# A change to a kernel

A Trainium2 kernel in raw Bass. Each change is traced through the code before it is run; then its result is given, and at the end why.

## The inputs

From the reference program:

~~~python
kernel_name = 'mk_early_fusion_d2_tok_img768_r4_059a9d'
~~~

The reference program's inputs, by name, type and shape:

~~~text
x: float32 [16, 3, 128, 128]
txt: float32 [16, 32, 192]
L0_tok_patch_w: float32 [192, 3, 16, 16]
L0_tok_patch_b: float32 [192]
L0_tok_ln_g: float32 [192]
L0_tok_ln_b: float32 [192]
L0_tok_qkv_w: float32 [192, 576]
L0_tok_qkv_b: float32 [576]
L0_tok_proj_w: float32 [192, 192]
L0_tok_proj_b: float32 [192]
L0_tok_ff1_w: float32 [192, 768]
L0_tok_ff1_b: float32 [768]
L0_tok_ff2_w: float32 [768, 192]
L0_tok_ff2_b: float32 [192]
L0_attn_w_qkv: float32 [192, 576]
L0_attn_w_proj: float32 [192, 192]
L0_attn_b_proj: float32 [192]
L0_attn_temperature: float32 [12, 1, 1]
L0_ffn_W1: float32 [16, 192, 192]
L0_ffn_b1: float32 [16, 192]
L0_ffn_W2: float32 [16, 192, 192]
L0_ffn_b2: float32 [16, 192]
L0_ffn_Wg: float32 [16, 192]
L0_ffn_bg: float32 [16]
L1_attn_fc1_w: float32 [96, 192]
L1_attn_fc1_b: float32 [96]
L1_attn_convA_w: float32 [64, 96]
L1_attn_convA_b: float32 [64]
L1_attn_convB_w: float32 [96, 64]
L1_attn_convB_b: float32 [96]
L1_attn_qkv_w: float32 [288, 96]
L1_attn_qkv_b: float32 [288]
L1_attn_rpb: float32 [4, 9, 9]
L1_attn_proj_w: float32 [96, 96]
L1_attn_proj_b: float32 [96]
L1_attn_fc2_w: float32 [192, 96]
L1_attn_fc2_b: float32 [192]
L1_ffn_router_w: float32 [16, 192]
L1_ffn_router_b: float32 [16]
L1_ffn_corr_bias: float32 [16]
L1_ffn_gWg: float32 [16, 192, 96]
L1_ffn_gbg: float32 [16, 96]
L1_ffn_gWu: float32 [16, 192, 96]
L1_ffn_gbu: float32 [16, 96]
L1_ffn_gWd: float32 [16, 96, 192]
L1_ffn_gbd: float32 [16, 192]
L1_ffn_sWg: float32 [192, 192]
L1_ffn_sbg: float32 [192]
L1_ffn_sWu: float32 [192, 192]
L1_ffn_sbu: float32 [192]
L1_ffn_sWd: float32 [192, 192]
L1_ffn_sbd: float32 [192]
~~~

## The kernel

This version passes the check below. Parts that the changes do not touch are left out, as marked.

~~~python
import concourse.bass as bass
from concourse import mybir
from contextlib import ExitStack
import numpy as np
F32 = mybir.dt.float32
F32R = mybir.dt.float32r
U32 = mybir.dt.uint32
I32 = mybir.dt.int32
ALU = mybir.AluOpType
ACT = mybir.ActivationFunctionType
AX = mybir.AxisListType
ds = bass.ds
B = 16
NI, NT = 64, 32
NA = NI + NT
D = 192
# ... lines 17 to 19 left out
NH = 12
DH = D // NH
HB = NH // 4
TOK = B * NA
NTILE = TOK // 128
EARLY_TILES = 2 * NTILE // 3
E = 16
SORT_TILES = TOK // 128 + E - 1
# ... lines 28 to 30 left out
HID = 96
QR, QC = 8, 16
KR, KCOL = 10, 20
NKEY = KR * KCOL
HKEY = NKEY // 2
COLS = NA // QC
PAIRS = E // 2 + 1
# ... lines 38 to 55 left out
    def sb(self, name, shape, dt=F32):
        return self.ctx.enter_context(self.nc.sbuf_tensor(f"{self.tag}_{name}", shape, dt))
    def sem(self, name):
        return self.whole.enter_context(self.nc.semaphore(f"{self.tag}_{name}"))
def norm_stats(nc, dve, mv, st, n):
    sv = st[:, 0:6 * n].rearrange("p (n s) -> p n s", s=6)
    mean, var, dif = mv[:, 0:n], mv[:, n:2 * n], mv[:, 2 * n:3 * n]
    dve.drain()
    nc.vector.tensor_tensor(mean, sv[:, :, 1], sv[:, :, 4], ALU.add)
    nc.vector.tensor_tensor(dif, sv[:, :, 1], sv[:, :, 4], ALU.subtract)
    nc.vector.tensor_tensor(var, sv[:, :, 2], sv[:, :, 5], ALU.add)
    dve.drain()
    nc.vector.tensor_scalar(mean, mean, 0.5, None, ALU.mult)
    nc.vector.tensor_scalar(var, var, 1.0 / D, EPS, ALU.mult, ALU.add)
    nc.vector.tensor_tensor(dif, dif, dif, ALU.mult)
    dve.drain()
    return nc.vector.scalar_tensor_tensor(var, dif, 0.25, var, ALU.mult, ALU.add)
# ... lines 73 to 75 left out
def add_rows(nc, W, dve, parts, H, rows):
    for rows_in, rows_due, part in parts:
        dve.wait_ge(rows_in, rows_due)
        cols = slice(D * part.start, D * part.stop)
# ... lines 80 to 83 left out
def embed(nc, W, ps, args, x0T):
    with ExitStack() as ctx:
        S = Scope(W, ctx, "em")
# ... lines 87 to 90 left out
        st = S.sb("st", [128, 6])
        mv = [S.sb(f"mv{p}", [128, 2]) for p in range(2)]
# ... lines 93 to 95 left out
        patched, var_ready, rstd_ready, x0_ready, turned, x0T_ready, ff_loaded, ff_high = map(
# ... lines 97 to 109 left out
                W["sem"]["b"], 16)
# ... lines 111 to 113 left out
            pe.wait_ge(W["sem"]["embed"], W["count"]["embed"])
# ... lines 115 to 131 left out
        def _(pool):
            def step(s, p):
                pool.wait_ge(var_ready, s + 1)
                nc.gpsimd.tensor_tensor(rs[p][:, :], mv[p][:, 1:2], W["mhalf"][:, 0:1], ALU.pow).then_inc(rstd_ready, 1)
# ... lines 136 to 144 left out
        def _(dve):
            def step(s, p):
# ... lines 147 to 151 left out
                if within(s - 1, n):
                    q = 1 - p
                    dve.wait_ge(rstd_ready, s)
                    wait(dve, turned, s - 2)
# ... lines 156 to 163 left out
                if within(s, n):
                    nc.vector.tensor_scalar(mv[p][:, 1:2], mv[p][:, 1:2], EPS, None, ALU.add).then_inc(var_ready, 1)
                if within(s - 1, n):
                    nc.vector.tensor_tensor(x0[q][:, :], x0[q][:, :], W["lnbpe"][:, :], ALU.add).then_inc(x0_ready, 1)
            dve.wait_ge(W["sem"]["embed"], W["count"]["embed"])
# ... lines 169 to 172 left out
        def _(act):
            def step(s, p):
                act.wait_ge(turned, s + 1)
# ... lines 176 to 180 left out
            for m in SPLIT_FF:
                nc.scalar.copy(W[m + "_high"][:, :], whole[m][:, :]).then_inc(ff_high, 1)
            steady(act, step, n, 2, n)
def feed_forward(nc, W, ps, nth, xin, out, res, h96=None):
    with ExitStack() as ctx:
        S = Scope(W, ctx, f"f{nth}")
        N = B * NI // 2
        T = B * NI
# ... lines 189 to 195 left out
        def due(eng, m, value):
# ... lines 197 to 199 left out
        def _(pe):
            pe.wait_ge(W["sem"]["ff"], W["count"]["ff"])
# ... lines 202 to 229 left out
            if h96 is not None:
                for b in range(0, B, 2):
                    i = b // 2
                    due(pe, "out_ready", 2 if b < B // 2 else 4)
                    wait(pe, W["h_ready"], i - 3)
# ... lines 235 to 239 left out
                    mm.then_inc(W["h_turned"], 1)
# ... lines 241 to 245 left out
        def _(act):
            for c in range(2):
                nc.scalar.copy(by_halves(x_high[c][:, :]), x_chunk(c)).then_inc(sems["x_high"], 1)
            for i in range(2 * KC):
                c, f = i // KC, i % KC
                due(act, "hidden", i + 1)
                due(act, "g_split", i + 1 - RING)
                nc.scalar.activation(g[i % RING][:, :], ps[:, i % 4, :], ACT.Gelu_apprx_tanh,
# ... lines 254 to 259 stand in the diff
                due(dve, "x_high", c + 1)
                nc.vector.tensor_tensor(by_halves(x_low[c][:, :]), x_chunk(c), by_halves(x_high[c][:, :].bitcast(F32)),
                                        ALU.subtract).then_inc(sems["x_split"], 1)
            for i in range(2 * KC):
                c, f = i // KC, i % KC
                due(dve, "g_high", i + 1)
# ... lines 266 to 268 left out
            for c in range(2):
                for m in range(2):
                    due(dve, "summed", 2 * c + m + 1)
                    src = ps[0:HALF, 4 + 2 * c + m, :]
                    at = slice(m * T + c * N, m * T + c * N + N)
                    if res is None:
                        nc.vector.tensor_scalar(out[0:HALF, at], src, W["ff2b"][:, m:m + 1], None,
                                                ALU.add).then_inc(sems["out_ready"], 1)
                    else:
# ... lines 278 to 287 stand in the diff
    TI = B * NI
    with ExitStack() as ctx:
        S = Scope(W, ctx, tag)
        xb = [S.sb(f"xb{p}", [HALF + 1, 2 * T]) for p in range(2)]
        qs = [S.sb(f"qs{p}", [128, 2 * T]) for p in range(2)]
        ks = S.sb("ks", [HALF, 2 * T])
        kd = [S.sb(f"kd{p}", [128, NH * T]) for p in range(2)]
# ... lines 295 to 301 left out
        (xb_ready, q_done, keys_done, qkv_done, q_ready, k_ready, kd_ready, v_ready, scored, masked, shifted, exp_done, p_turned,
         pT_ready, weighed, on_ready, o_turned, oT_ready, projected, added) = map(S.sem, [
# ... lines 304 to 306 left out
        if full:
            xn_ready, x_turned, stored = map(
                S.sem, ["xn_ready", "x_turned", "stored"])
# ... lines 310 to 316 stand in the diff
        bq, bk, bo, bt = 4, 5, 6, 7
# ... lines 318 to 324 stand in the diff
            @block.sync
            def _(sp):
                def step(s, p):
                    sp.wait_ge(added, s + 1)
                    sp.dma_start(h_dram[ds(s * NA, NA), :], h96[:, ds(s * D, D)]).then_inc(stored, 16)
                steady(sp, step, B, 2, B)
# ... lines 331 to 339 stand in the diff
            def window(b, p):
                wait(pool, qkv_done, b - 1)
                for k in range(2):
                    cp = nc.gpsimd.tensor_copy(xb[p][0:HALF, T * k:T * k + T], yT[:, ds(k * TI + b * T, T)])
                cp.then_inc(xb_ready, 1)
            def spread_k(b, p):
                pool.wait_ge(k_ready, b + 1)
                nc.gpsimd.tensor_tensor(
                    kd[p][0:HALF, :].rearrange("r (g m n) -> r g m n", g=2, m=NH // 2),
                    ks[:, :].rearrange("r (g n) -> r g n", g=2)[:, :, None, :].broadcast_to([HALF, 2, NH // 2, T]),
                    W["own"][:, None, :, None].broadcast_to([HALF, 2, NH // 2, T]), ALU.mult).then_inc(kd_ready, 1)
            def step(s, p):
# ... lines 352 to 357 stand in the diff
            pe.wait_ge(ones_set, ones_due)
            pe.wait_ge(W["sem"][w], W["count"][w])
            def turn_x(b, p):
                wait(pe, k_ready, b)
                pe.wait_ge(xn_ready, b + 1)
# ... lines 363 to 366 left out
            def heads(p, at, bank):
                for g in range(2):
                    for k in range(2):
                        mm = nc.tensor.matmul(ps[0:HALF, bank, T * g:T * g + T],
                                              W["qk"][w][0:HALF + k, 2 * D * k + at + HALF * g:2 * D * k + at + HALF * (g + 1)],
# ... lines 372 to 394 left out
            def turn_p(b, p):
                pe.wait_ge(exp_done, b + 1)
                pe.wait_ge(masked, min(b + 2, n) if isinstance(b, int) else b + 2)
# ... lines 398 to 443 left out
        def _(act):
            act.wait_ge(ones_set, ones_due)
            def copy_q(b, p):
                act.wait_ge(q_done, b + 1)
                nc.scalar.copy(qs[p][0:HALF, :], ps[0:HALF, bq, 0:2 * T]).then_inc(q_ready, 1)
# ... lines 449 to 452 left out
            def copy_k(b, p):
                act.wait_ge(keys_done, b + 1)
                nc.scalar.copy(ks[:, :], ps[0:HALF, bk, 0:2 * T]).then_inc(k_ready, 1)
# ... lines 456 to 463 left out
            def copy_x(b, p):
                act.wait_ge(x_turned, b + 1)
                nc.scalar.copy(xb[p][0:HALF, :], ps[0:HALF, bk, XC:XC + 2 * T]).then_inc(xb_ready, 1)
            def copy_o(b, p):
                act.wait_ge(o_turned, b + 1)
                nc.scalar.copy(oT[0:HALF, :], ps[0:HALF, bt, 0:2 * T]).then_inc(oT_ready, 1)
            def step(s, p):
                for stage, lag in ((copy_v, 2), (copy_k, 1), (copy_q, 1), (copy_o, 4), (copy_pT, 3), (copy_x, 0),
                                   (exp, 2)):
                    if within(s - lag, n) and (full or stage is not copy_x):
                        stage(s - lag, (p + lag) % 2)
            steady(act, step, n + 4, 6, n)
        @block.vector
# ... lines 477 to 485 stand in the diff
                nc.vector.memset(qs[p][HALF:128, :], 0.0).then_inc(ones_set, 1)
            nc.vector.memset(oT[HALF:HALF + 1, :], 1.0).then_inc(ones_set, 1)
            if full:
                nc.vector.tensor_scalar(ntemp[:, :], W["temp"][:, :], -1.0, None, ALU.mult)
                dve.drain()
                for j in range(NH):
                    nc.vector.tensor_scalar(dm[:, T * j:T * j + T], W["ident"][0:T, 0:T], ntemp[:, j:j + 1], 1.0,
                                            ALU.mult, ALU.add)
                dve.wait_ge(rstd_ready, norm_due)
            def norm(b, p):
                wait(dve, x_turned, b - 1)
                nc.vector.tensor_scalar(xn[p][:, :], h96[:, ds(b * D, D)], mv[:, ds(b, 1)], rs[:, ds(b, 1)],
                                        ALU.subtract, ALU.mult).then_inc(xn_ready, 1)
            def mask(b, p):
                dve.wait_ge(scored, b + 1)
                if full:
                    nc.vector.tensor_tensor(p_[p][:, :].rearrange("t (c n) -> t c n", c=4), scores,
                                            dm[:, :].rearrange("t (c n) -> t c n", c=4), ALU.mult).then_inc(masked, 1)
# ... lines 504 to 520 left out
            def normalize(b, p):
# ... lines 522 to 525 left out
                nc.vector.tensor_tensor(on[:, :].rearrange("t (h d) -> t h d", h=NH), o[:, :, 0:DH],
                                        rec[:, :, None].broadcast_to([T, NH, DH]), ALU.mult).then_inc(on_ready, 1)
# ... lines 528 to 553 left out
def choose(nc, dve, top, at, values, n):
    for t in range(n):
        nc.vector.max(top[:, 8 * t:8 * t + 8], values[:, E * t:E * t + E])
    dve.drain()
    for t in range(n):
        nc.vector.max_index(at[:, 8 * t:8 * t + 8], top[:, 8 * t:8 * t + 8], values[:, E * t:E * t + E])
    dve.drain()
def route(nc, W, ps, H, h_dram, sorted_dram, xn_all, slot, owner):
    with ExitStack() as ctx:
        S = Scope(W, ctx, "rt")
        n = NTILE
        st, mv, rs = W["row_stats"], S.sb("mv", [128, 3 * n]), S.sb("rs", [128, n])
# ... lines 566 to 568 left out
        top, at = S.sb("top", [128, 8 * n]), S.sb("at", [128, 8 * n], U32)
# ... lines 570 to 578 left out
        before = S.sb("before", [1, SORT_TILES * E])
        ownf = S.sb("ownf", [1, SORT_TILES])
        (xn_ready, kept, turned, xT_ready, gated, oh_ready, counted,
         slot_ready, scattered, zeroed) = map(S.sem, [
             "xn_ready", "kept", "turned", "xT_ready", "gated",
             "oh_ready", "counted", "slot_ready", "scattered", "zeroed"])
        ones_set, ones_due = W["ones_set"], W["due"]("ones_set", 2)
        stat_done, rstd_ready, norm_due = W["stat_done"], W["rstd_ready"], W["due"]("norm", 1)
# ... lines 587 to 589 left out
        def _(sp):
# ... lines 591 to 593 left out
            sp.dma_start(sorted_dram.rearrange("(t p) d -> p t d", p=128),
                         W["zero"][:, None, :].broadcast_to([128, SORT_TILES, D])).then_inc(zeroed, 16)
        @block.gpsimd
        def _(pool):
            pool.wait_ge(stat_done, norm_due)
            nc.gpsimd.tensor_tensor(rs[:, :], mv[:, n:2 * n], W["mhalf"][:, 0:1].broadcast_to([128, n]),
                                    ALU.pow).then_inc(rstd_ready, 1)
            def step(s, p):
                pool.wait_ge(xn_ready, s + 1)
                nc.gpsimd.tensor_copy(xn_all[:, ds(s * D, D)], xn[p][:, :]).then_inc(kept, 1)
# ... lines 604 to 606 left out
            pool.wait_ge(kept, n)
# ... lines 608 to 613 left out
        def _(pe):
            pe.wait_ge(ones_set, ones_due)
            pe.wait_ge(W["sem"]["moe1"], W["count"]["moe1"])
            def step(s, p):
                if within(s, n):
                    pe.wait_ge(xn_ready, s + 1)
                    wait(pe, xT_ready, s - 1)
# ... lines 621 to 623 left out
                    mm.then_inc(turned, 1)
                if within(s - 1, n):
                    wait(pe, xT_ready, s)
# ... lines 627 to 629 left out
                    mm.then_inc(gated, 1)
# ... lines 631 to 635 left out
        def _(act):
            def step(s, p):
                act.wait_ge(turned, s + 1)
                wait(act, gated, s - 1)
                nc.scalar.copy(xT[p][0:HALF, :], ps[0:HALF, p, 0:256]).then_inc(xT_ready, 1)
            act.wait_ge(ones_set, ones_due)
            steady(act, step, n, 2, n)
        @block.vector
        def _(dve):
            for p in range(2):
                nc.vector.memset(xT[p][HALF:HALF + 1, :], 1.0).then_inc(ones_set, 1)
# ... lines 647 to 650 left out
            norm_stats(nc, dve, mv, st, n).then_inc(stat_done, 1)
# ... lines 652 to 654 left out
            def step(s, p):
                wait(dve, turned, s - 1)
                wait(dve, kept, s - 1)
                nc.vector.tensor_scalar(xn[p][:, :], H[:, ds(s * D, D)], mv[:, ds(s, 1)], rs[:, ds(s, 1)],
                                        ALU.subtract, ALU.mult).then_inc(xn_ready, 1)
            steady(dve, step, n, 2, n)
            dve.wait_ge(gated, n)
# ... lines 662 to 666 left out
            nc.vector.tensor_tensor(oh[:, :].rearrange("p (t e) -> p t e", t=n),
                                    W["iota"][:, None, 0:E].broadcast_to([128, n, E]),
                                    first[:, :, None].broadcast_to([128, n, E]), ALU.is_equal).then_inc(oh_ready, 1)
# ... lines 670 to 674 left out
            nc.vector.tensor_tensor(over[:, :].rearrange("p (e k) -> p e k", e=E),
                                    total[:, :, None].broadcast_to([128, E, n]),
                                    W["steps"][:, None, 0:n].broadcast_to([128, E, n]), ALU.is_gt)
            dve.drain()
            nc.vector.tensor_reduce(tiles[:, :], over[:, :].rearrange("p (e k) -> p e k", e=E), AX.X, ALU.add)
            dve.drain()
            nc.vector.tensor_copy(cnt[0][:, LEAD:], tiles[:, :])
# ... lines 682 to 705 stand in the diff
        n = SORT_TILES
        RING = 4
        xr = [S.sb(f"xr{r}", [128, D]) for r in range(RING)]
        xT = [S.sb(f"xT{p}", [HALF + 1, 256]) for p in range(2)]
# ... lines 710 to 714 left out
        (x_turned, xT_ready, up_done, g_ready, g_turned, gT_ready, down_done, y_ready) = map(S.sem, [
             "x_turned", "xT_ready", "up_done", "g_ready", "g_turned", "gT_ready", "down_done", "y_ready"])
        parts = [(S.sem("early_gathered"), 16 * EARLY_TILES, slice(0, EARLY_TILES)),
                 (S.sem("late_gathered"), 16 * (NTILE - EARLY_TILES), slice(EARLY_TILES, NTILE))]
        ones_set, ones_due = W["ones_set"], W["due"]("ones_set", 4)
# ... lines 720 to 739 left out
        def _(pe):
            pe.wait_ge(ones_set, ones_due)
            pe.wait_ge(W["sem"]["moe1"], W["count"]["moe1"])
# ... lines 743 to 746 left out
            def step(s, r):
# ... lines 748 to 758 left out
                if within(s - 1, n):
                    pe.wait_ge(xT_ready, s)
# ... lines 761 to 779 left out
        def _(act):
            act.wait_ge(ones_set, ones_due)
            def step(s, p):
                if within(s, n):
                    act.wait_ge(x_turned, s + 1)
                    nc.scalar.copy(xT[p][0:HALF, :], ps[0:HALF, p, 0:256]).then_inc(xT_ready, 1)
# ... lines 786 to 790 left out
        def _(dve):
            for x in xT + gT:
                nc.vector.memset(x[HALF:HALF + 1, :], 1.0).then_inc(ones_set, 1)
            dve.wait_ge(ones_set, ones_due)
# ... lines 795 to 814 left out
def squeeze(nc, W, ps, args, H, xsT, bias):
    with ExitStack() as ctx:
        S = Scope(W, ctx, "sq")
        n, N = NTILE, 512
        st, mv, rs = W["row_stats"], S.sb("mv", [128, 3 * n]), S.sb("rs", [128, n])
        xn = [S.sb(f"xn{p}", [128, D]) for p in range(2)]
        xnT = S.sb("xnT", [HALF, 2 * TOK])
# ... lines 822 to 825 left out
        (xn_ready, summed, turned, xnT_ready, fc_done, fc_ready, a_done, a_ready,
         b_done, b_ready) = map(S.sem, [
             "xn_ready", "summed", "turned", "xnT_ready", "fc_done", "fc_ready",
             "a_done", "a_ready", "b_done", "b_ready"])
        stat_done, rstd_ready, norm_due = W["stat_done"], W["rstd_ready"], W["due"]("norm", 1)
# ... lines 831 to 845 left out
            pool.wait_ge(W["sem"]["nat"], W["count"]["nat"])
# ... lines 847 to 857 left out
            pe.wait_ge(W["sem"]["nat"], W["count"]["nat"])
# ... lines 859 to 895 left out
            dve.wait_ge(W["sem"]["nat"], W["count"]["nat"])
# ... lines 897 to 921 left out
def neighborhood(nc, W, ps, args, xsT, bias, near_dram):
    with ExitStack() as ctx:
        S = Scope(W, ctx, "nb")
        N = 512
        qT = S.sb("qT", [128, TOK])
        kd = S.sb("kd", [128, NH2 * TOK])
# ... lines 928 to 947 left out
        ones_set, ones_due = W["ones_set"], W["due"]("ones_set", 4)
        block = ctx.enter_context(nc.Block())
        xs3 = xsT[0:HID + 1, :].rearrange("f (i j) -> f i j", i=B)
        q3 = qT[:, :].rearrange("f (i j) -> f i j", i=B)
        k4 = kd[:, :].rearrange("f (h i j) -> f h i j", h=NH2, i=B)
        scores = ps[:, 0:2, 0:2 * NKEY]
# ... lines 954 to 989 left out
        def _(pool):
            nc.gpsimd.memset(kd[:, :], 0.0).then_inc(ones_set, 1)
            pool.wait_ge(q_ready, TOK // N)
            def window(t, g):
# ... lines 994 to 1007 left out
        def _(pe):
            pe.wait_ge(W["sem"]["nat"], W["count"]["nat"])
# ... lines 1010 to 1016 left out
            pe.wait_ge(ones_set, ones_due)
# ... lines 1018 to 1057 left out
        def _(act):
# ... lines 1059 to 1061 left out
            act.wait_ge(ones_set, ones_due)
            def copy_o(t, g):
                act.wait_ge(weighed, t + 1)
                nc.scalar.copy(oT[:, :], ps[0:HID, bo, 0:128]).then_inc(oT_ready, 1)
            def copy_v(t, g):
# ... lines 1067 to 1069 left out
                for h in range(NH2):
                    at = HID * h + DH2 * h
# ... lines 1072 to 1075 left out
            def copy_pT(t, g):
                act.wait_ge(p_turned, 2 * t + 1)
                nc.scalar.copy(pT[:, 0:512], ps[0:HKEY, bt, :]).then_inc(pT_ready, 1)
# ... lines 1079 to 1088 left out
            def split_high(t, g):
                act.wait_ge(piece_loaded[g], 16 * (t - g) + 32)
                nc.scalar.copy(W["gu_high"][:, piece_columns("gu", t)], piece["gu"][g][:, :])
                nc.scalar.copy(dn_piece(t, 0), by_half(piece["dn"][g])).then_inc(high_ready, 1)
            run(act, [(copy_o, 4), (copy_v, 2), (copy_pT, 3), (bias_z, 4), (split_high, 2), (exp, 1)])
        @block.vector
        def _(dve):
            nc.vector.memset(zT[HID:HID + 1, :], 1.0).then_inc(ones_set, 1)
            for p in range(2):
                nc.vector.memset(v[p][:, :], 0.0).then_inc(ones_set, 1)
            dve.wait_ge(ones_set, ones_due)
# ... lines 1100 to 1107 left out
            def normalize(t, g):
# ... lines 1109 to 1112 left out
                nc.vector.tensor_tensor(p3, p3, rec[:, :, None].broadcast_to([128, NH2, NKEY]),
                                        ALU.mult).then_inc(p_ready, 1)
            def mask(t, g):
                dve.wait_ge(scored, t + 1)
                nc.vector.tensor_tensor(pr[g][:, :].rearrange("p (j n) -> p j n", j=2), scores,
# ... lines 1118 to 1121 left out
                wait(dve, stored[g], 8 * (t - g))
                nc.vector.tensor_copy(y[g][:, :], ps[:, by, 0:D]).then_inc(y_ready, 1)
            def biggest(t, g):
                dve.drain()
# ... lines 1126 to 1151 stand in the diff
        block = ctx.enter_context(nc.Block())
        @block.sync
        def _(sp):
            for rows_in, _, part in parts:
                sp.dma_start(add[:, :].rearrange("p (t d) -> p t d", t=n)[:, part, :],
                             near_dram.rearrange("(t p) d -> p t d", p=128)[:, part, :]).then_inc(rows_in, 16)
        @block.gpsimd
        def _(pool):
            pool.wait_ge(stat_done, norm_due)
            nc.gpsimd.tensor_tensor(rs[:, :], mv[:, n:2 * n], W["mhalf"][:, 0:1].broadcast_to([128, n]),
                                    ALU.pow).then_inc(rstd_ready, 1)
            def step(s, p):
                pool.wait_ge(xT_ready, s + 1)
                nc.gpsimd.tensor_copy(xnT[0:HALF, :].rearrange("f (k t) -> f k t", k=2)[:, :, ds(128 * s, 128)],
                                      xT[p][0:HALF, :].rearrange("f (k t) -> f k t", k=2)).then_inc(kept, 1)
            steady(pool, step, n, 2, n)
        @block.tensor
        def _(pe):
            pe.wait_ge(ones_set, ones_due)
            pe.wait_ge(W["sem"]["moe2"], W["count"]["moe2"])
            def step(s, p):
                if within(s, n):
                    pe.wait_ge(xn_ready, s + 1)
# ... lines 1175 to 1177 left out
                    mm.then_inc(turned, 1)
                if within(s - 1, n):
                    wait(pe, xT_ready, s)
# ... lines 1181 to 1183 left out
                    mm.then_inc(gated, 1)
            steady(pe, step, n + 1, 2, n)
        @block.scalar
        def _(act):
            act.wait_ge(ones_set, ones_due)
            def step(s, p):
                act.wait_ge(turned, s + 1)
                wait(act, gated, s - 1)
                wait(act, kept, s - 1)
                nc.scalar.copy(xT[p][0:HALF, :], ps[0:HALF, p, 0:256]).then_inc(xT_ready, 1)
            steady(act, step, n, 2, n)
            act.wait_ge(gated, n)
            nc.scalar.activation(sc[:, :], ps[:, 2, 0:n * E], ACT.Sigmoid).then_inc(sig_done, 1)
        @block.vector
        def _(dve):
            for p in range(2):
                nc.vector.memset(xT[p][HALF:HALF + 1, :], 1.0).then_inc(ones_set, 1)
            add_rows(nc, W, dve, parts, H, add)
            norm_stats(nc, dve, mv, st, n).then_inc(stat_done, 1)
            dve.wait_ge(rstd_ready, norm_due)
            def step(s, p):
                wait(dve, turned, s - 1)
# ... lines 1206 to 1267 stand in the diff
        WP = 4 * I2
        xb = [S.sb(f"xb{p}", [HALF + 1, 256], F32R) for p in range(2)]
        xlow = [S.sb(f"xlow{p}", [HALF + 1, 256], F32R) for p in range(2)]
        sg = [S.sb(f"sg{i}", [128, 2 * I2]) for i in range(P3)]
        hh = [S.sb(f"hh{i}", [128, 2 * (I2 + 1)]) for i in range(P3)]
# ... lines 1273 to 1278 stand in the diff
        ones_set, ones_due = W["ones_set"], W["due"]("ones_set", 4)
        block = ctx.enter_context(nc.Block())
        def out_parts(part):
            return ps[:, 6, 0:2 * D].rearrange("p (b q n) -> p b q n", q=2, n=HALF)[:, :, part, :]
# ... lines 1283 to 1285 left out
        def lagging(t, q, lag):
            if q >= lag:
                return t, q - lag
            if isinstance(t, int) and t == 0:
# ... lines 1290 to 1292 left out
        def _(sp):
            def tile(t, p):
                sp.wait_ge(y_ready, t + 1)
                sp.dma_start(out_dram[ds(128 * t, 128), :], y[p][:, :]).then_inc(stored[p], 16)
# ... lines 1297 to 1310 left out
        def _(pe):
            pe.wait_ge(ones_set, ones_due)
# ... lines 1313 to 1324 left out
            def turn(t, q):
# ... lines 1326 to 1330 left out
                mm.then_inc(turned, 1)
# ... lines 1332 to 1358 left out
        def _(act):
# ... lines 1360 to 1365 left out
            def copy_h(t, q):
                i = q % P3
                act.wait_ge(turned, PAIRS * t + q + 1)
                nc.scalar.copy(hT[i][:, :], ps[0:I2 + 1, 3 + i, 0:256]).then_inc(hT_ready, 1)
# ... lines 1370 to 1376 left out
        def _(dve):
            for p in range(2):
                for b, v in ((xb, W["ones"]), (xlow, W["zero"])):
# ... lines 1380 to 1385 stand in the diff
                nc.vector.tensor_tensor(hlow[i][:, :], ps[0:I2 + 1, 3 + i, 0:256], hT[i][:, :].bitcast(F32),
                                        ALU.subtract).then_inc(hlow_ready, 1)
            def weigh(t, q):
                i = q % P3
                dve.wait_ge(sg_ready, PAIRS * t + q + 1)
                for j in range(2):
                    o = (I2 + 1) * j
                    c = share[:, ds(t * 2 * PAIRS + 2 * q + j, 1)]
                    last = nc.vector.scalar_tensor_tensor(
                        hh[i][:, o:o + I2], sg[i][:, I2 * j:I2 * j + I2], c,
                        ps[:, i, 2 * I2 * j + I2:2 * I2 * (j + 1)], ALU.mult, ALU.mult)
                nc.vector.tensor_copy(hh[i][:, I2:2 * (I2 + 1):I2 + 1],
                                      share[:, ds(t * 2 * PAIRS + 2 * q, 2)]).then_inc(hh_ready, 1)
# ... lines 1399 to 1441 left out
def load(nc, W, args, groups, eng):
    for name, (_, _, g) in WEIGHTS.items():
        if g in groups:
            eng.dma_start(W[name][:, :], args[name]).then_inc(W["sem"][g], 16)
def build(nc, args):
    with ExitStack() as ctx:
# ... lines 1448 to 1450 left out
        W = {"nc": nc, "whole": ctx, **hold(("ident",), ctx)}
        S = Scope(W, ctx, "w")
# ... lines 1453 to 1455 left out
        W["sem"] = {g: S.sem("loaded_" + g) for g in groups if g != "ident"}
        W["count"] = {g: 16 * sum(x[2] == g for x in WEIGHTS.values()) for g in groups}
        W["count"]["b"] += 16
        W["sem"]["ident"] = W["sem"]["embed"]
        W["count"]["embed"] += W["count"]["ident"]
        ps = ctx.enter_context(nc.psum_tensor("ps", [128, 8, 512], F32))
        slot = S.sb("slot", [128, NTILE], U32)
        owner = S.sb("owner", [1, SORT_TILES], I32)
        W["row_stats"] = S.sb("row_stats", [128, 6 * NTILE])
        share = S.sb("share", [128, NTILE * 2 * PAIRS])
# ... lines 1466 to 1468 left out
        due = {"ones_set": 0, "norm": 0, "early_rows": 0, "late_rows": 0}
# ... lines 1470 to 1474 left out
        near_dram = nc.dram_tensor("near_rows", (TOK, D), F32, kind="Internal").ap()
        sorted_dram = nc.dram_tensor("sorted_rows", (SORT_TILES * 128, D), F32, kind="Internal").ap()
        done_dram = nc.dram_tensor("done_rows", (SORT_TILES * 128, D), F32, kind="Internal").ap()
        H = S.sb("H", [128, NTILE * D])
# ... lines 1479 to 1482 left out
        for m, w in SPLIT_FF.items():
            for part in ("_high", "_low"):
                W[m + part] = early.enter_context(nc.sbuf_tensor("w_" + m + part, list(w), F32R))
        W["ff_sems"] = {m: S.sem("ff_" + m) for m in FF_COUNTS}
        for m in ("h_turned", "h_ready"):
            W[m] = S.sem(m)
        for m in ("qk", "v", "proj"):
            W[m] = {w: W[f"{m}_{w}"] for w in "ab"}
# ... lines 1491 to 1496 stand in the diff
                with ExitStack() as start:
                    W.update(hold(("embed",), start))
                    W["lnbpe"] = Scope(W, start, "w").sb("lnbpe", [128, D])
                    with nc.Block() as block:
                        @block.sync
                        def _(sp):
                            load(nc, W, args, ("ident", "embed"), sp)
# ... lines 1504 to 1507 left out
                    embed(nc, W, ps, args, x0T)
# ... lines 1509 to 1512 left out
        with middle:
            M = Scope(W, middle, "m")
            xn_all = M.sb("xn_all", [128, NTILE * D])
            route(nc, W, ps, H, h_dram, sorted_dram, xn_all, slot, owner)
            experts_one(nc, W, ps, H, sorted_dram, done_dram, xn_all, slot, owner)
# ... lines 1518 to 1521 left out
        with ExitStack() as mid:
            M = Scope(W, mid, "s")
            xsT = M.sb("xsT", [HID + 1, TOK])
            bias = [[M.sb(f"bias{c}{g}", [128, NH2 * NKEY]) for g in range(2)] for c in range(3)]
# ... lines 1526 to 1533 stand in the diff
        o = np.zeros((HALF + 1, 2, w.shape[1]), f)
        o[:HALF] = w.reshape(2, HALF, -1).transpose(1, 0, 2)
        if bias is not None:
# ... lines 1537 to 1540 left out
    def rows(v, p=128):
        return np.broadcast_to(v, (p, v.shape[-1]))
# ... lines 1543 to 1618 left out
def kernel(**inputs):
# ... lines 1620 to 1623 left out
    args = {k: nc.dram_tensor("in_" + k, v.shape, F32, kind="ExternalInput").ap() for k, v in arrays.items()}
    args["out"] = nc.dram_tensor("out_rows", (TOK, D), F32, kind="ExternalOutput").ap()
# ... lines 1626 to 1628 left out
~~~

## The check

Each version is built for the chip and then run in the instruction-level simulator with its race detector on. The run must end, and the outputs must be finite and agree with the reference within bounds. A version can fail by a data race, a semaphore race, a deadlock, NaN or inf, wrong values, a read of memory that it has not written, or a refusal by the build. The simulator fills memory that was never written with NaN and refuses most reads of bytes that still belong to an earlier tile.

## Change 1, to the kernel above

~~~diff
--- before.py
+++ after.py
@@ -254,6 +254,11 @@
                                      bias=W["ff1b"][:, f:f + 1]).then_inc(sems["gelu_done"], 1)
                 due(act, "gelu_done", i + 1)
                 nc.scalar.copy(g_high[c][:, f * N:f * N + N], g[i % RING][:, :]).then_inc(sems["g_high"], 1)
+            if h96 is not None:
+                for i in range(B // 2):
+                    act.wait_ge(W["h_turned"], i + 1)
+                    nc.scalar.copy(h96[0:NI, 2 * D * i:2 * D * i + 2 * D],
+                                   ps[0:NI, i % 4, 0:2 * D]).then_inc(W["h_ready"], 1)
         @block.vector
         def _(dve):
             for c in range(2):
@@ -278,10 +283,11 @@
                         nc.vector.scalar_tensor_tensor(out[0:HALF, at], src, W["ff2b"][:, m:m + 1],
                                                        res[0:HALF, at], ALU.add, ALU.add).then_inc(sems["out_ready"], 1)
             if h96 is not None:
+                dve.wait_ge(W["sem"]["b"], W["count"]["b"])
                 for i in range(B // 2):
-                    dve.wait_ge(W["h_turned"], i + 1)
-                    nc.vector.tensor_copy(h96[0:NI, 2 * D * i:2 * D * i + 2 * D],
-                                          ps[0:NI, i % 4, 0:2 * D]).then_inc(W["h_ready"], 1)
+                    dve.wait_ge(W["h_ready"], i + 1)
+                    for b in (2 * i, 2 * i + 1):
+                        nc.vector.bn_stats(W["h_stats"][:, 6 * b:6 * b + 6], h96[:, b * D:b * D + D])
 def attention(nc, W, ps, tag, T, w, yT, x0T, x1T, h96, h_dram):
     full = h96 is not None
     n = B if full else B * NI // T
@@ -310,7 +316,6 @@
             dm = S.sb("dm", [T, NH * T])
             ntemp = S.sb("ntemp", [T, NH])
             xn = [S.sb(f"xn{p}", [T, D]) for p in range(2)]
-            st = S.sb("st", [T, 6 * B])
             mv = S.sb("mv", [T, 3 * B])
             rs = S.sb("rs", [T, B])
         scores = ps[0:T, 0:4, 0:HB * T]
@@ -318,7 +323,7 @@
         RC = 2 * T
         XC = 2 * NA
         VC = 2 * T
-        ones_set, ones_due = W["ones_set"], W["due"]("ones_set", 9)
+        ones_set, ones_due = W["ones_set"], W["due"]("ones_set", 7)
         stat_done, rstd_ready, norm_due = W["stat_done"], W["rstd_ready"], W["due"]("norm", int(full))
         block = ctx.enter_context(nc.Block())
         if full:
@@ -331,9 +336,11 @@
                 sp.wait_ge(stored, 16 * B)
         @block.gpsimd
         def _(pool):
-            for p in range(2):
-                nc.gpsimd.memset(kd[p][:, :], 0.0).then_inc(ones_set, 1)
+            def clear(p):
+                nc.gpsimd.memset(kd[p][:, :], 0.0)
             if full:
+                for p in range(2):
+                    clear(p)
                 pool.wait_ge(stat_done, norm_due)
                 nc.gpsimd.tensor_tensor(rs[:, :], mv[:, B:2 * B], W["mhalf"][0:T, 0:1].broadcast_to([T, B]),
                                         ALU.pow).then_inc(rstd_ready, 1)
@@ -352,6 +359,8 @@
                 for stage, lag in ((window, 0), (spread_k, 1)):
                     if within(s - lag, n) and (not full or stage is not window):
                         stage(s - lag, (p + lag) % 2)
+                        if stage is window and isinstance(s, int) and s < 2:
+                            clear(s)
             steady(pool, step, n + 1, 4, n)
         @block.tensor
         def _(pe):
@@ -477,9 +486,7 @@
         def _(dve):
             dve.wait_ge(W["sem"][w], W["count"][w])
             if full:
-                for b in range(B):
-                    nc.vector.bn_stats(st[:, 6 * b:6 * b + 6], h96[:, b * D:b * D + D])
-                norm_stats(nc, dve, mv, st, B).then_inc(stat_done, 1)
+                norm_stats(nc, dve, mv, W["h_stats"], B).then_inc(stat_done, 1)
             for p in range(2):
                 nc.vector.memset(xb[p][HALF:HALF + 1, :], 1.0).then_inc(ones_set, 1)
                 nc.vector.memset(v[p][:, :], 1.0).then_inc(ones_set, 1)
@@ -682,24 +689,26 @@
             dve.drain()
             ends = prefix_sum(nc, dve, cnt, LEAD, E, 1)[:, LEAD:]
             nc.vector.tensor_tensor(base[:, :], ends, tiles[:, :], ALU.subtract)
-            nc.vector.tensor_tensor(before[:, :].rearrange("p (j e) -> p j e", j=SORT_TILES),
-                                    ends[0:1, None, :].broadcast_to([1, SORT_TILES, E]),
-                                    W["iota"][0:1, 0:SORT_TILES, None].broadcast_to([1, SORT_TILES, E]), ALU.is_le)
             nc.vector.tensor_tensor(rank[:, :], ps[:, 3, 0:n * E], c[:, (LEAD - 1) * E:(LEAD + n - 1) * E], ALU.add)
             dve.drain()
             nc.vector.tensor_scalar(base[:, :], base[:, :], 128.0, None, ALU.mult)
-            nc.vector.tensor_reduce(ownf[:, :], before[:, :].rearrange("p (j e) -> p j e", j=SORT_TILES), AX.X,
-                                    ALU.add)
             dve.drain()
             r3 = rank[:, :].rearrange("p (t e) -> p t e", t=n)
             nc.vector.tensor_tensor(r3, r3, base[:, None, :].broadcast_to([128, n, E]), ALU.add)
-            nc.vector.tensor_scalar(owner[:, :], ownf[:, :], float(E - 1), float(2 * D), ALU.min, ALU.mult)
             dve.drain()
             nc.vector.tensor_tensor(rank[:, :], rank[:, :], oh[:, :], ALU.mult)
             dve.drain()
             nc.vector.tensor_reduce(posf[:, :], r3, AX.X, ALU.add)
             dve.drain()
             nc.vector.tensor_copy(slot[:, :], posf[:, :]).then_inc(slot_ready, 1)
+            nc.vector.tensor_tensor(before[:, :].rearrange("p (j e) -> p j e", j=SORT_TILES),
+                                    ends[0:1, None, :].broadcast_to([1, SORT_TILES, E]),
+                                    W["iota"][0:1, 0:SORT_TILES, None].broadcast_to([1, SORT_TILES, E]), ALU.is_le)
+            dve.drain()
+            nc.vector.tensor_reduce(ownf[:, :], before[:, :].rearrange("p (j e) -> p j e", j=SORT_TILES), AX.X,
+                                    ALU.add)
+            dve.drain()
+            nc.vector.tensor_scalar(owner[:, :], ownf[:, :], float(E - 1), float(2 * D), ALU.min, ALU.mult)
 def experts_one(nc, W, ps, H, sorted_dram, done_dram, xn_all, slot, owner):
     with ExitStack() as ctx:
         S = Scope(W, ctx, "e1")
@@ -1126,26 +1135,16 @@
                 nc.vector.tensor_reduce(nmax[g][:, :], pr[g][:, :].rearrange("p (h n) -> p h n", h=NH2), AX.X,
                                         ALU.max, negate=True).then_inc(shifted, 1)
             run(dve, [(copy_pT, 3), (normalize, 2), (mask, 1), (biggest, 1), (copy_y, 4)])
-def route_four(nc, W, ps, H, near_dram, xnT, share):
+def route_four(nc, W, ps, H, near_dram, xnT, sc, sig_done):
     with ExitStack() as ctx:
         S = Scope(W, ctx, "rf")
-        n, G = NTILE, 4
+        n = NTILE
         add = S.sb("add", [128, n * D])
         st, mv, rs = W["row_stats"], S.sb("mv", [128, 3 * n]), S.sb("rs", [128, n])
         xn = [S.sb(f"xn{p}", [128, D]) for p in range(2)]
         xT = [S.sb(f"xT{p}", [HALF + 1, 256]) for p in range(2)]
-        sc, sfc = S.sb("sc", [128, n * E]), S.sb("sfc", [128, n * E])
-        pair = S.sb("pair", [128, n * G * 6])
-        gs = S.sb("gs", [128, n * G])
-        ge, gt = S.sb("ge", [128, n * G * G]), S.sb("gt", [128, n * G * G])
-        gm = S.sb("gm", [128, n * G])
-        top, at = S.sb("top", [128, 8 * n]), S.sb("at", [128, 8 * n], U32)
-        atf = S.sb("atf", [128, 8 * n])
-        hit = S.sb("hit", [128, n * 4 * E])
-        sel = S.sb("sel", [128, n * E])
-        tot = S.sb("tot", [128, n])
-        (xn_ready, turned, xT_ready, gated, kept, sig_done) = map(S.sem, [
-            "xn_ready", "turned", "xT_ready", "gated", "kept", "sig_done"])
+        (xn_ready, turned, xT_ready, gated, kept) = map(S.sem, [
+            "xn_ready", "turned", "xT_ready", "gated", "kept"])
         parts = row_parts(W)
         ones_set, ones_due = W["ones_set"], W["due"]("ones_set", 2)
         stat_done, rstd_ready, norm_due = W["stat_done"], W["rstd_ready"], W["due"]("norm", 1)
@@ -1206,62 +1205,73 @@
                 nc.vector.tensor_scalar(xn[p][:, :], H[:, ds(s * D, D)], mv[:, ds(s, 1)], rs[:, ds(s, 1)],
                                         ALU.subtract, ALU.mult).then_inc(xn_ready, 1)
             steady(dve, step, n, 2, n)
-            dve.wait_ge(sig_done, 1)
-            dve.wait_ge(W["sem"]["moe2"], W["count"]["moe2"])
-            t3 = lambda x: x[:, :].rearrange("p (t e) -> p t e", t=n)
-            nc.vector.tensor_tensor(t3(sfc), t3(sc), W["corr"][:, None, :].broadcast_to([128, n, E]), ALU.add)
-            dve.drain()
-            s4 = sfc[:, :].rearrange("p (g e) -> p g e", e=4)
-            p6 = pair[:, :].rearrange("p (g e) -> p g e", e=6)
-            nc.vector.tensor_tensor(p6[:, :, 0:3], s4[:, :, 0:3], s4[:, :, 1:4], ALU.add)
-            nc.vector.tensor_tensor(p6[:, :, 3:5], s4[:, :, 0:2], s4[:, :, 2:4], ALU.add)
-            nc.vector.tensor_tensor(p6[:, :, 5:6], s4[:, :, 0:1], s4[:, :, 3:4], ALU.add)
-            dve.drain()
-            nc.vector.tensor_reduce(gs[:, :], p6, AX.X, ALU.max)
-            dve.drain()
-            mine = gs[:, :].rearrange("p (t g) -> p t g", g=G)[:, :, :, None].broadcast_to([128, n, G, G])
-            other = gs[:, :].rearrange("p (t g) -> p t g", g=G)[:, :, None, :].broadcast_to([128, n, G, G])
-            q4 = lambda x: x[:, :].rearrange("p (t g h) -> p t g h", g=G, h=G)
-            q3 = lambda x: x[:, :].rearrange("p (t g) -> p t g", g=G * G)
-            nc.vector.tensor_tensor(q4(ge), other, mine, ALU.is_ge)
-            nc.vector.tensor_tensor(q4(gt), other, mine, ALU.is_gt)
-            dve.drain()
-            nc.vector.tensor_tensor(q3(ge), q3(ge), W["earlier"][:, None, :].broadcast_to([128, n, G * G]), ALU.mult)
-            nc.vector.tensor_tensor(q3(gt), q3(gt), W["later"][:, None, :].broadcast_to([128, n, G * G]), ALU.mult)
-            dve.drain()
-            nc.vector.tensor_tensor(ge[:, :], ge[:, :], gt[:, :], ALU.add)
-            dve.drain()
-            nc.vector.tensor_reduce(gm[:, :], ge[:, :].rearrange("p (g h) -> p g h", h=G), AX.X, ALU.add)
-            dve.drain()
-            nc.vector.tensor_scalar(gm[:, :], gm[:, :], 1.5, None, ALU.is_lt)
-            dve.drain()
-            nc.vector.tensor_tensor(s4, s4, gm[:, :, None].broadcast_to([128, n * G, 4]), ALU.mult)
-            dve.drain()
-            choose(nc, dve, top, at, sfc, n)
-            nc.vector.tensor_copy(atf[:, :], at[:, :])
-            dve.drain()
-            h4 = hit[:, :].rearrange("p (t k e) -> p t k e", t=n, k=4)
-            nc.vector.tensor_tensor(
-                h4, W["iota"][:, None, None, 0:E].broadcast_to([128, n, 4, E]),
-                atf[:, :].rearrange("p (t k) -> p t k", t=n)[:, :, 0:4, None].broadcast_to([128, n, 4, E]),
-                ALU.is_equal)
-            dve.drain()
-            nc.vector.tensor_reduce(t3(sel), hit[:, :].rearrange("p (t k e) -> p t e k", t=n, k=4), AX.X, ALU.add)
-            dve.drain()
-            nc.vector.tensor_tensor(sel[:, :], sel[:, :], sc[:, :], ALU.mult)
-            dve.drain()
-            nc.vector.tensor_reduce(tot[:, :], t3(sel), AX.X, ALU.add)
-            dve.drain()
-            nc.vector.tensor_scalar(tot[:, :], tot[:, :], 1e-20, None, ALU.add)
-            dve.drain()
-            nc.vector.reciprocal(tot[:, :], tot[:, :])
-            dve.drain()
-            nc.vector.tensor_tensor(t3(sel), t3(sel), tot[:, :, None].broadcast_to([128, n, E]), ALU.mult)
-            dve.drain()
-            s18 = share[:, :].rearrange("p (t e) -> p t e", t=n)
-            nc.vector.tensor_scalar(s18[:, :, 0:E], t3(sel), 2.5, None, ALU.mult)
-            nc.vector.memset(s18[:, :, E:E + 2], 1.0)
-def experts_four(nc, W, ps, H, xnT, share, out_dram):
+def share_buffers(S):
+    n, G, bufs = NTILE, 4, {}
+    for name, cols in (("sfc", n * E), ("pair", n * G * 6), ("gs", n * G), ("ge", n * G * G), ("gt", n * G * G),
+                       ("gm", n * G), ("top", 8 * n), ("atf", 8 * n), ("hit", n * 4 * E), ("sel", n * E), ("tot", n)):
+        bufs[name] = S.sb(name, [128, cols])
+    bufs["at"] = S.sb("at", [128, 8 * n], U32)
+    return bufs
+def expert_shares(nc, W, dve, bufs, sc, sig_done, share):
+    n, G = NTILE, 4
+    sfc, pair, gs, ge, gt, gm, top, at, atf, hit, sel, tot = (
+        bufs[m] for m in ("sfc", "pair", "gs", "ge", "gt", "gm", "top", "at", "atf", "hit", "sel", "tot"))
+    dve.wait_ge(sig_done, 1)
+    dve.wait_ge(W["sem"]["moe2"], W["count"]["moe2"])
+    t3 = lambda x: x[:, :].rearrange("p (t e) -> p t e", t=n)
+    nc.vector.tensor_tensor(t3(sfc), t3(sc), W["corr"][:, None, :].broadcast_to([128, n, E]), ALU.add)
+    dve.drain()
+    s4 = sfc[:, :].rearrange("p (g e) -> p g e", e=4)
+    p6 = pair[:, :].rearrange("p (g e) -> p g e", e=6)
+    nc.vector.tensor_tensor(p6[:, :, 0:3], s4[:, :, 0:3], s4[:, :, 1:4], ALU.add)
+    nc.vector.tensor_tensor(p6[:, :, 3:5], s4[:, :, 0:2], s4[:, :, 2:4], ALU.add)
+    nc.vector.tensor_tensor(p6[:, :, 5:6], s4[:, :, 0:1], s4[:, :, 3:4], ALU.add)
+    dve.drain()
+    nc.vector.tensor_reduce(gs[:, :], p6, AX.X, ALU.max)
+    dve.drain()
+    mine = gs[:, :].rearrange("p (t g) -> p t g", g=G)[:, :, :, None].broadcast_to([128, n, G, G])
+    other = gs[:, :].rearrange("p (t g) -> p t g", g=G)[:, :, None, :].broadcast_to([128, n, G, G])
+    q4 = lambda x: x[:, :].rearrange("p (t g h) -> p t g h", g=G, h=G)
+    q3 = lambda x: x[:, :].rearrange("p (t g) -> p t g", g=G * G)
+    nc.vector.tensor_tensor(q4(ge), other, mine, ALU.is_ge)
+    nc.vector.tensor_tensor(q4(gt), other, mine, ALU.is_gt)
+    dve.drain()
+    nc.vector.tensor_tensor(q3(ge), q3(ge), W["earlier"][:, None, :].broadcast_to([128, n, G * G]), ALU.mult)
+    nc.vector.tensor_tensor(q3(gt), q3(gt), W["later"][:, None, :].broadcast_to([128, n, G * G]), ALU.mult)
+    dve.drain()
+    nc.vector.tensor_tensor(ge[:, :], ge[:, :], gt[:, :], ALU.add)
+    dve.drain()
+    nc.vector.tensor_reduce(gm[:, :], ge[:, :].rearrange("p (g h) -> p g h", h=G), AX.X, ALU.add)
+    dve.drain()
+    nc.vector.tensor_scalar(gm[:, :], gm[:, :], 1.5, None, ALU.is_lt)
+    dve.drain()
+    nc.vector.tensor_tensor(s4, s4, gm[:, :, None].broadcast_to([128, n * G, 4]), ALU.mult)
+    dve.drain()
+    choose(nc, dve, top, at, sfc, n)
+    nc.vector.tensor_copy(atf[:, :], at[:, :])
+    dve.drain()
+    h4 = hit[:, :].rearrange("p (t k e) -> p t k e", t=n, k=4)
+    nc.vector.tensor_tensor(
+        h4, W["iota"][:, None, None, 0:E].broadcast_to([128, n, 4, E]),
+        atf[:, :].rearrange("p (t k) -> p t k", t=n)[:, :, 0:4, None].broadcast_to([128, n, 4, E]),
+        ALU.is_equal)
+    dve.drain()
+    nc.vector.tensor_reduce(t3(sel), hit[:, :].rearrange("p (t k e) -> p t e k", t=n, k=4), AX.X, ALU.add)
+    dve.drain()
+    nc.vector.tensor_tensor(sel[:, :], sel[:, :], sc[:, :], ALU.mult)
+    dve.drain()
+    nc.vector.tensor_reduce(tot[:, :], t3(sel), AX.X, ALU.add)
+    dve.drain()
+    nc.vector.tensor_scalar(tot[:, :], tot[:, :], 1e-20, None, ALU.add)
+    dve.drain()
+    nc.vector.reciprocal(tot[:, :], tot[:, :])
+    dve.drain()
+    nc.vector.tensor_tensor(t3(sel), t3(sel), tot[:, :, None].broadcast_to([128, n, E]), ALU.mult)
+    dve.drain()
+    s18 = share[:, :].rearrange("p (t e) -> p t e", t=n)
+    nc.vector.tensor_scalar(s18[:, :, 0:E], t3(sel), 2.5, None, ALU.mult)
+    nc.vector.memset(s18[:, :, E:E + 2], 1.0)
+def experts_four(nc, W, ps, H, xnT, sc, sig_done, share, out_dram):
     with ExitStack() as ctx:
         S = Scope(W, ctx, "e4")
         n, P3 = NTILE, 3
@@ -1273,6 +1283,7 @@
         hT = [S.sb(f"hT{i}", [I2 + 1, 256], F32R) for i in range(P3)]
         hlow = [S.sb(f"hlow{i}", [I2 + 1, 256], F32R) for i in range(P3)]
         y = [S.sb(f"y{p}", [128, D]) for p in range(2)]
+        share_bufs = share_buffers(S)
         stored = [S.sem(f"stored{p}") for p in range(2)]
         (xb_ready, up_done, sg_ready, hh_ready, turned, hT_ready, hlow_ready, summed, y_ready) = map(S.sem, [
             "xb_ready", "up_done", "sg_ready", "hh_ready", "turned", "hT_ready", "hlow_ready", "summed", "y_ready"])
@@ -1380,6 +1391,8 @@
                     nc.vector.tensor_copy(b[p][HALF:HALF + 1, :].rearrange("f (k t) -> f k t", k=2),
                                           v[HALF:HALF + 1, None, 0:128].broadcast_to([1, 2, 128])
                                           ).then_inc(ones_set, 1)
+            expert_shares(nc, W, dve, share_bufs, sc, sig_done, share)
+            dve.drain()
             def split_h(t, q):
                 i = q % P3
                 dve.wait_ge(hT_ready, PAIRS * t + q + 1)
@@ -1491,6 +1504,7 @@
         with early:
             E1 = Scope(W, early, "h")
             h96 = W["h96"] = E1.sb("h96", [NA, B * D])
+            W["h_stats"] = E1.sb("h_stats", [NA, 6 * B])
             with ExitStack() as first:
                 A = Scope(W, first, "x")
                 x0T, x1T, yT = (A.sb(m, [HALF, 2 * B * NI]) for m in ("x0T", "x1T", "yT"))
@@ -1526,8 +1540,9 @@
             squeeze(nc, W, ps, args, H, xsT, bias)
             neighborhood(nc, W, ps, args, xsT, bias, near_dram)
         xnT = S.sb("xnT", [HALF, 2 * TOK])
-        route_four(nc, W, ps, H, near_dram, xnT, share)
-        experts_four(nc, W, ps, H, xnT, share, args["out"])
+        scores, scores_ready = S.sb("scores", [128, NTILE * E]), S.sem("scores_ready")
+        route_four(nc, W, ps, H, near_dram, xnT, scores, scores_ready)
+        experts_four(nc, W, ps, H, xnT, scores, scores_ready, share, args["out"])
 def laid_out(i):
     f = np.float32
     def halves(w, bias=None):
~~~

### Trace

1. The diff in order.
- ff act: eight copies `ps[0:NI, i % 4, 0:2 * D]` to `h96`, incrementing `h_ready`.
- ff dve: loses those copies, waits on `b` and `h_ready`, and writes `W["h_stats"]` with `bn_stats`.
- attention: `st` goes, the `ones_set` count goes 9 to 7, and the two `kd` memsets become `clear(p)` with no increment. Full clears first; otherwise clear follows window 0 and 1.
- attention dve: `norm_stats` reads `W["h_stats"]`.
- route: `before`, `ownf`, `owner` move after `slot_ready`.
- route_four: the share arithmetic becomes `expert_shares`, called in experts_four. `sc` and its semaphore come from build, and scratch comes from `share_buffers`.
- build: adds `h_stats`, `scores`, `scores_ready`.

2. Transposed rows in feed_forward. PE for i=0 waits `out_ready` 2, writes bank 0 and increments `h_turned`. Act has issued its 2*KC activations by program order, waits `h_turned` >= 1, copies columns 0..383, and `h_ready` becomes 1. At i=4, bank 0 is reused after `wait(pe, W["h_ready"], i - 3)`, which is 1, so the copy of i=0 is done. At i=7, bank 3 needs `h_ready` 4, the copy of i=3. ScalarE may read fp32 PSUM and write SBUF, and 64 partitions start at 0 on both sides.

3. Can this deadlock? PE for i>=4 needs `out_ready` 4, from dve's two-by-two loop, which precedes dve's new waits. Dve's sums need `g_high` from act, which act issues before its copy loop. No edge points back from act's copies into that loop.

4. Are all 96 rows of `h96` written before `bn_stats`? Rows 0..63 come from act: i+1 covers images 2i and 2i+1, columns up to 384(i+1). For i=7 that ends at 3072 = B*D. Rows 64..95 are not act's. The embed line ending in `W["sem"]["b"], 16` with `W["count"]["b"] += 16` indicates a load outside the weight table, and dve now waits for the full `b` count. The destination and the issue point of the other `b` loads are left out, so that part stays unproved. Nothing printed contradicts it.

5. `h_stats` is [96, 96], and image 15 writes columns 90..95. Its reader is `norm_stats`, which opens with `dve.drain()`. A semaphore or a drain is what a Vector read-after-write needs in the Trainium skill's page on VectorE perf modes, and the drain supplies completion. `E1` lives on `early`, outside both feed_forward and attention, so the bytes survive.

6. Count for `ones_set`: xb 2, v 2, qs 2, oT 1, total 7. The removed kd pair explains 9 to 7.

7. Is the full case's `kd` clear ordered before its readers and overwriter? Pool issues clear(0), clear(1), then the pow with `rstd_ready`. Dve waits `rstd_ready`, then norm, PE turn, act copy_x, keys, copy_k, `k_ready`, and only then does pool run `spread_k`. The skill's GPSIMD page states that each core starts N+1 when its share of N is finished, so the pow completing on a core follows that core's clears.

8. The other attention is less closed. Pool s=0: window(0), `xb_ready` 1, clear(0). s=1: window(1), clear(1), spread_k(0) after `k_ready` >= 1. s=2: window(2), spread_k(1). On Pool's side `k_ready` 1 depends only on `xb_ready` 1, which came before clear(0), so no semaphore chain places clear(0) before spread_k(0). Both write `kd[0]`, on one engine and on the same partitions 0..95.

9. Does that same-engine overwrite harm? The GPSIMD page assigns core k partitions 16k..16k+15 of every instruction, starting N+1 after its share of N. Its warning concerns reading partitions that a different core wrote. Here memset and multiply touch identical partitions per core, and neither reads what the other wrote. The zero therefore precedes the product.

10. Rows 96..127 of `kd` are cleared only by the memset and read by PE after `kd_ready`. Spread_k covers partitions 0..95, so cores 6 and 7 send only a dummy request, which they reach after their memset share. The same form is in `window`, where only the second `tensor_copy` increments for both. Whether the detector counts a last increment as covering an earlier Pool write to other partitions remains a small risk.

11. Do both clears happen? `isinstance(s, int) and s < 2` needs steps 0 and 1 traced as plain integers. Pool uses `steady(..., n + 1, 4, n)`; the body of `steady` is left out. With a lag of 1, `within(s - lag, n)` must be resolved at s=0, and pair parity puts the loop's start at 2 or more. Clears alternate p = s, matching kd[0] and kd[1].

12. Route. `before` still reads `ends`, and no printed line between overwrites `cnt`. Drains separate before, ownf, owner. `owner` has no increment now; its reader is experts_one, in the next block. Does a block end order completions? In route_four the last `kept` (12) is never waited for, as act reaches only s-1, yet xnT is read in the next block. Passing thus depends on the block end completing work, and `owner` uses the same boundary.

13. `sc`: act's Sigmoid increments `sig_done` once and dve waits 1 in experts_four, with `moe2` waited too. Its PSUM source bank 2 is written by experts_four PE after that same block end. The shares body matches the removed one line for line, including drains. `gm`, `hit`, `sel` and `at` (U32) keep their sizes. After the call, `dve.drain()` comes before `weigh` reads `share`, and no printed other engine reads it. `ones_set` 4 there is unaffected, since the memory fills precede the call.

14. Could experts_four stall? Dve's arithmetic waits only on semaphores already due from earlier blocks or loads, so PE and act just wait longer. Scratch is 2220 columns x 4 = 8880 bytes, plus 768 for scores; the total beside the expert weights cannot be formed from the printed lines.

15. Weighing: no certain fault emerges. The riskiest access is the unsignalled `clear(0)` before `spread_k(0, 0)`, closed by Pool's per-core order and by `kd_ready` for PE. Detector strictness there and SBUF space in experts_four remain as residual doubts. The forecast is a pass.

Verdict before the run: it passes the check (chance of passing: 73 in 100).

### Result

The version failed with a data race.

~~~text
RaceCondition: Single-core race (core 0)
WRITE(aa_kd0) without proper synchronization with prior op WRITE(aa_kd0) which is Pool instruction #31, but this WRITE is only synchronized with Pool instructions through #30.
Prior Instruction I-740 :  PL Memset out=[dt.float32@aa_kd0_set:[[1536, 128], [1, 1536]]] mode=Const constant=0 
Current Instruction I-745 :  PL TensorTensor wait:S[aa_k_ready]>=1 out=[dt.float32@aa_kd0_set:[[1536, 96], [1, 1536]]] in=[dt.float32@aa_ks_set:[[256, 96], [128, 2], [0, 6], [1, 128]], dt.float32@w_own_set:[[6, 96], [0, 2], [1, 6], [0, 128]]] op=AluOpType.mult  update:S[aa_kd_ready]++1
~~~

## Trying a fix

The message names two Pool writes of `kd[0]` in attention `aa`: the Memset is I-740, Pool instruction #31, and the TensorTensor is I-745. Step 8 saw this missing chain and step 9 dismissed it. I-745 waits for `k_ready` 1, which rests on `xb_ready` 1 from `window(0)`. That increment covers Pool only through #30. `clear(0)` follows it, and the change took `then_inc(ones_set, 1)` off the memset. `clear(1)` before `spread_k(1)` has the same gap. A repair must complete both clears before any `spread_k`. A drain beside `clear(s)` does so, and PE still starts at seven `ones_set` increments. In the full case the `rstd_ready` chain already covers the clears.

~~~diff
--- before.py
+++ after.py
@@ -362,4 +362,5 @@
                         if stage is window and isinstance(s, int) and s < 2:
                             clear(s)
+                            pool.drain()
             steady(pool, step, n + 1, 4, n)
         @block.tensor
~~~

Both drains precede `spread_k(0)` in step 1, so each multiply starts after both memsets, and `kd_ready` then covers rows 96 to 127 for PE too. Neither drain waits on another engine, and no count or buffer changes. The risks are that a Pool drain, printed nowhere here, is not credited like the Vector ones, and that a later fault in the moved copies, `owner` or the shares was hidden. A pass is likelier than not. Chance of passing: 80 in 100.

The patched version passed the check.

The run confirms that a drain after each clear orders the `kd` writes, and so cures the reported race; it was not run on a chip. The first drain also holds `window(1)` until `clear(0)` is complete, which the reported race does not need. "`clear(1)` before `spread_k(1)` has the same gap" is likely false: a left-out wait probably puts `k_ready` 2 after `kd_ready` 1. So "must complete both clears before any `spread_k`" overstates the need; no run tested either drain alone.

## Why change 1 failed

The race detector's message gives the rule: an overwrite on the same Pool queue needs the earlier write's completion ordered before it, and issue order does not count. The Trainium skill's PSUM page says that a drain waits for the engine to go fully idle. Before the change, PE and act waited for the memsets' `ones_set` increments. A chip would likely be unharmed (not run), since each core clears before it multiplies its own partitions. On that reading the drains add an order that the race detector asks for and leave the values on a chip as they were.

The trace in hindsight. Step 8 found the exact pair and chain: "no semaphore chain places clear(0) before spread_k(0)". Step 9 then closed it with the per-core order of the GPSIMD page. That argument concerns the chip; it was assumed that the race detector grants it too.

The printed code pointed the other way. Each memset had carried `.then_inc(ones_set, 1)`. Step 6 settled 9 to 7 as a count and never asked what order those two increments carried.

Step 10 put its doubt on the wrong point. Here one increment does cover the earlier Pool instructions; what lacked cover was the memset after it. That also supports step 7, where `rstd_ready` follows both clears. Step 15 named the right access but called it closed.

`clear(1)` before `spread_k(1)` likely lacks the gap (not run): Pool issues `spread_k(0)` after `clear(1)`, and the copy behind `k_ready` 2 overwrites the single `ks` that `spread_k(0)` reads. In a race-free run that copy must follow `kd_ready` 1, whose increment covers `clear(1)`. The drain after `clear(1)` in the patched version is then likely spare.

Step 5 credits the VectorE page with too much: for a read-after-write that page names a semaphore, one intervening Vector op or forced strict ordering, while the statement that a drain waits for an idle engine is on the PSUM page.

To carry over. When a memset loses its semaphore increment or moves behind the instruction whose increment starts the chain, check that the later write to the same buffer on that Pool queue still waits on something covering the memset, or that a drain stands between. An argument about Q7 core order speaks for the chip, not for the race detector.
